# A change to a kernel

A Trainium2 kernel in Tile for eight cores. Each change is traced through the code before it is run; then its result is given, and at the end why.

## The inputs

From the reference program:

~~~python
kernel_name = 'mk_macaron_d1_jaxref_r8_884b83'
~~~

The reference program's inputs, by name, type and shape, before any split over the cores:

~~~text
L0_attn_hidden_states: bfloat16 [8, 512, 128]
L0_attn_Wq: bfloat16 [128, 128]
L0_attn_bq: bfloat16 [128]
L0_attn_Wk: bfloat16 [128, 128]
L0_attn_bk: bfloat16 [128]
L0_attn_Wv: bfloat16 [128, 128]
L0_attn_bv: bfloat16 [128]
L0_attn_Wo: bfloat16 [128, 128]
L0_attn_bo: bfloat16 [128]
L0_attn_memory_keys: bfloat16 [1, 4096, 128]
L0_attn_memory_values: bfloat16 [1, 4096, 128]
L0_attn_memory_age: bfloat16 [1, 4096]
L0_ffn_gate_w: bfloat16 [8, 128]
L0_ffn_expert_bias: bfloat16 [8]
L0_ffn_w_up: bfloat16 [8, 176, 128]
L0_ffn_w_down: bfloat16 [8, 128, 176]
L0_ffn_shared_w_up: bfloat16 [176, 128]
L0_ffn_shared_w_down: bfloat16 [128, 176]
~~~

## The kernel

This version passes the check below.

~~~python
import concourse.tile as tile
from concourse import bass, mybir
from concourse.masks import make_identity
F32 = mybir.dt.float32
BF = mybir.dt.bfloat16
ACTF = mybir.ActivationFunctionType
ALU = mybir.AluOpType
AX = mybir.AxisListType
P = 128
NT = 4
D = 128
NU = 14
MC = 32
SCALE = 128.0 ** -0.5
def input_shard_spec():
    return {"L0_attn_hidden_states": (("core_a", "core_b", "hbm"), None, None)}
def kernel(tc, ins, outs):
    nc = tc.nc
    out = outs[0]
    groups = [(0, 2), (2, 2)]
    x_in = ins["L0_attn_hidden_states"]
    with (
        tc.sbuf_pool(name="const", bufs=1) as cst,
        tc.sbuf_pool(name="work", bufs=2) as wk,
        tc.psum_pool(name="ps", bufs=1) as ps,
    ):
        xt = cst.tile([P, NT, D], BF, name="xt")
        nc.sync.dma_start(out=xt[:], in_=x_in[0].rearrange("(p t) d -> p t d", p=P))
        wuA = cst.tile([P, 8, D], BF, name="wuA")
        nc.scalar.dma_start(out=wuA[:], in_=ins["L0_ffn_w_up"][:, 0:128, :].rearrange("e h d -> h e d"))
        gw = cst.tile([8, D], BF, name="gw")
        nc.sync.dma_start(out=gw[:], in_=ins["L0_ffn_gate_w"][:, :])
        wsu = cst.tile([88, 2, D], BF, name="wsu")
        nc.sync.dma_start(out=wsu[:], in_=ins["L0_ffn_shared_w_up"].rearrange("(p c) d -> p c d", c=2))
        wuB = cst.tile([P, 4, D], BF, name="wuB")
        nc.gpsimd.memset(wuB[:], 0.0)
        wu2 = ins["L0_ffn_w_up"][:, 128:176, :].rearrange("(k a) h d -> a h k d", a=2)
        for a in range(2):
            nc.scalar.dma_start(out=wuB[64 * a:64 * a + 48, :, :], in_=wu2[a])
        wd = cst.tile([P, 8, 176], BF, name="wd")
        nc.sync.dma_start(out=wd[:], in_=ins["L0_ffn_w_down"].rearrange("e d h -> d e h"))
        wsd = cst.tile([P, 176], BF, name="wsd")
        nc.scalar.dma_start(out=wsd[:], in_=ins["L0_ffn_shared_w_down"][:, :])
        eb = cst.tile([P, 8], BF, name="eb")
        nc.scalar.dma_start(out=eb[:], in_=ins["L0_ffn_expert_bias"][:].unsqueeze(0).to_broadcast([P, 8]))
        kk = cst.tile([P, MC, D], BF, name="kk")
        nc.sync.dma_start(out=kk[:], in_=ins["L0_attn_memory_keys"][0].rearrange("(p c) d -> p c d", c=MC))
        wq = cst.tile([P, D], BF, name="wq")
        bq = cst.tile([P, 1], BF, name="bq")
        wo = cst.tile([P, D], BF, name="wo")
        bo = cst.tile([P, D], BF, name="bo")
        vv = cst.tile([P, MC, 130], BF, name="vv")
        nc.sync.dma_start(out=vv[:, :, 0:128], in_=ins["L0_attn_memory_values"][0].rearrange("(p c) d -> p c d", c=MC))
        ident = cst.tile([P, P], BF, name="ident")
        make_identity(nc, ident[:])
        nc.gpsimd.dma_start(out=wq[:], in_=ins["L0_attn_Wq"][:, :])
        nc.gpsimd.dma_start(out=wo[:], in_=ins["L0_attn_Wo"][:, :])
        nc.gpsimd.dma_start(out=bq[:], in_=ins["L0_attn_bq"][:].unsqueeze(1))
        nc.gpsimd.dma_start(out=bo[:], in_=ins["L0_attn_bo"][:].unsqueeze(0).to_broadcast([P, D]))
        junk = cst.tile([P, 512], BF, name="junk")
        mhalf = cst.tile([P, NT], F32, name="mhalf")
        avgm = cst.tile([P, P], BF, name="avgm")
        cen = cst.tile([P, P], BF, name="cen")
        ones = cst.tile([P, P], BF, name="ones")
        selk = cst.tile([64, 9], BF, name="selk")
        sel = cst.tile([64, 9, P], BF, name="sel")
        gT = cst.tile([P, 8], BF, name="gT")
        S8 = cst.tile([P, 8], F32, name="S8")
        wuT = cst.tile([P, NU, P], BF, name="wuT")
        wdT = cst.tile([P, NU, D], BF, name="wdT")
        wdB = cst.tile([P, 4, 2, 64], BF, name="wdB")
        wqT = cst.tile([P, D], BF, name="wqT")
        woT = cst.tile([P, D], BF, name="woT")
        kT = cst.tile([P, MC, P], BF, name="kT")
        shift = cst.tile([P, 1], F32, name="shift")
        RX1 = cst.tile([P, NT, 2, 32], BF, name="RX1")
        RX2 = {}
        for i in range(len(groups)):
            RX2[i] = cst.tile([P, groups[i][1], 2, 32], BF, name=f"RX2_{i}")
        V, A, G = nc.vector, nc.scalar, nc.gpsimd
        def mm(o, l, r, start=True, stop=True):
            nc.tensor.matmul(out=o, lhsT=l, rhs=r, start=start, stop=stop, skip_group_check=True)
        def tpose(o, i, n=P):
            nc.tensor.transpose(o, i, ident[0:n, 0:n])
        def psum(name, shape, dt, tag):
            return ps.tile(shape, dt, name=name, tag=tag, bufs=2 if tag in ("sc", "up") else 1)
        qT = {}
        x1, x1b, x2, o3 = {}, {}, {}, {}
        def ln_stats(src, n, nm):
            st = wk.tile([P, n, 6], F32, name="st" + nm, tag="st")
            mv = wk.tile([P, n, 2], F32, name="mv" + nm, tag="mv")
            rs = wk.tile([P, n, 1], F32, name="rs" + nm, tag="rs")
            for t in range(n):
                V.bn_stats(st[:, t, :], src[:, t, :])
            for t in range(n):
                V.bn_aggr(mv[:, t, :], st[:, t, :])
            V.tensor_scalar(out=rs[:], in0=mv[:, :, 1:2], scalar1=1e-5, scalar2=None, op0=ALU.add)
            G.tensor_tensor(out=rs[:], in0=rs[:], in1=mhalf[:, 0:n].unsqueeze(2), op=ALU.pow)
            return mv, rs
        def ln_T(src, n, nm, tag):
            mv, rs = ln_stats(src, n, nm)
            yield
            xn = wk.tile([P, n, D], BF, name="xn" + nm, tag="xn")
            for t in range(n):
                V.tensor_scalar(out=xn[:, t, :], in0=src[:, t, :], scalar1=mv[:, t, 0:1], scalar2=rs[:, t, :],
                                op0=ALU.subtract, op1=ALU.mult)
            yield
            pt = psum("xp" + nm, [P, n, P], BF, tag)
            for t in range(n):
                tpose(pt[:, t, :], xn[:, t, :])
            xT = wk.tile([P, n * P], BF, name="xT" + nm, tag="xT")
            V.tensor_copy(xT[:].rearrange("p (t k) -> p t k", t=n), pt[:])
            yield xT
        def pre(i):
            n = groups[i][1]
            N = n * P
            nm = f"a{i}"
            xT = None
            for xT in ln_T(x1[i], n, nm, "dn"):
                yield
            qp = psum("qp" + nm, [P, N], F32, "dn")
            mm(qp[:], wqT[:], xT[:])
            qT[i] = wk.tile([P, N], BF, name="qT" + nm, tag="qT")
            V.tensor_scalar(out=qT[i][:], in0=qp[:], scalar1=bq[:, 0:1], scalar2=None, op0=ALU.add)
            yield
        def make_shift(i):
            sp = psum("smp", [P, 512], F32, "sc")
            mm(sp[:], qT[i][:, 0:P], kT[:, 0:4, :].rearrange("p a b -> p (a b)"))
            mx = wk.tile([P, 1], BF, name="mx", tag="mx")
            V.reduce_max(mx[:], sp[:], axis=AX.X)
            mp = psum("mp", [P, 1], F32, "dn")
            mm(mp[:], avgm[:], mx[:])
            V.tensor_copy(shift[:], mp[:])
        def att(i):
            n = groups[i][1]
            N = n * P
            nm = f"a{i}"
            per = 1024 // N
            S = MC // per
            av = None
            prs = {}
            for s in range(S + 2):
                if s < S:
                    sc = psum("sc" + nm, [P, per, N], F32, "sc")
                    for j in range(per):
                        mm(sc[:, j, :], kT[:, s * per + j, :], qT[i][:])
                    prs[s] = wk.tile([P, per, N], BF, name="pr" + nm, tag="pr", bufs=4)
                    A.activation(out=prs[s][:], in_=sc[:], func=ACTF.Exp, bias=shift[:, 0:1], scale=SCALE)
                if s >= 2:
                    if av is None:
                        av = psum("av" + nm, [P, n, 129], F32, "av")
                    for j in range(per):
                        c = (s - 2) * per + j
                        for t in range(n):
                            mm(av[:, t, :], prs[s - 2][:, j, t * P:(t + 1) * P], vv[:, c, 0:129], start=(c == 0 and t == 0), stop=(c == MC - 1))
                yield
            rc = wk.tile([P, n, 1], F32, name="rc" + nm, tag="rc")
            V.reciprocal(rc[:], av[:, :, 128:129])
            mo = wk.tile([P, n, D], BF, name="mo" + nm, tag="mo")
            V.tensor_tensor(out=mo[:], in0=av[:, :, 0:128], in1=rc[:].to_broadcast([P, n, D]), op=ALU.mult)
            yield
            mp2 = psum("mT" + nm, [P, n, P], BF, "av")
            for t in range(n):
                tpose(mp2[:, t, :], mo[:, t, :])
            moT = wk.tile([P, n, P], BF, name="moT" + nm, tag="moT")
            V.tensor_copy(moT[:], mp2[:])
            yield
            op = psum("op" + nm, [P, n, D], F32, "av")
            for t in range(n):
                mm(op[:, t, :], moT[:, t, :], woT[:])
            x2[i] = cst.tile([P, n, D], F32, name=f"x2_{i}")
            V.tensor_tensor(out=x2[i][:], in0=op[:], in1=x1b[i][:], op=ALU.add)
            yield
        def gate2(i, act):
            n = groups[i][1]
            N = n * P
            nm = f"g{i}"
            xT = None
            for xT in ln_T(x2[i], n, nm, "up"):
                yield None
            lg = psum("lg" + nm, [P, n, 8], F32, "up")
            for t in range(n):
                mm(lg[:, t, :], xT[:, t * P:(t + 1) * P], gT[:])
            th = wk.tile([P, n, 8], F32, name="th" + nm, tag="th")
            A.activation(out=th[:], in_=lg[:], func=ACTF.Tanh, scale=0.5)
            yield None
            sg = wk.tile([P, n, 8], F32, name="sg" + nm, tag="sg")
            V.tensor_scalar(out=sg[:], in0=th[:], scalar1=0.5, scalar2=0.5, op0=ALU.mult, op1=ALU.add)
            bi = wk.tile([P, n, 8], F32, name="bi" + nm, tag="bi")
            V.tensor_tensor(out=bi[:], in0=sg[:], in1=eb[:].unsqueeze(1).to_broadcast([P, n, 8]), op=ALU.add)
            m8 = wk.tile([P, n, 8], F32, name="m8" + nm, tag="m8")
            for t in range(n):
                V.max(out=m8[:, t, :], in_=bi[:, t, :])
            for t in range(n):
                V.scalar_tensor_tensor(out=RX2[i][:, t, :, 0:8], in0=bi[:, t, :].unsqueeze(1).to_broadcast([P, 2, 8]),
                                       scalar=m8[:, t, 1:2], in1=sg[:, t, :].unsqueeze(1).to_broadcast([P, 2, 8]),
                                       op0=ALU.is_ge, op1=ALU.mult)
            yield None
            gp = psum("gp" + nm, [64, N], BF, "up")
            for t in range(n):
                tpose(gp[:, t * P:(t + 1) * P], RX2[i][:, t, :, :].rearrange("p a b -> p (a b)"))
            gr = wk.tile([64, N], BF, name="gr" + nm, tag="gr")
            V.tensor_copy(gr[:], gp[:])
            yield (xT[:], xT[:], gr[:])
        def ffn(nm, n, xs, xc, gr, utag, act_relu, pool_sq, fin):
            N = n * P
            U = 512 // N
            xg = wk.tile([P, 8, N], BF, name="xg" + nm, tag="xg")
            h = wk.tile([P, NU, N], BF, name="h" + nm, tag="h")
            dn = None
            todo, sqs = [], []
            cnt = [0]
            nd = [0]
            def bcast(o, e):
                r0 = 32 * (e % 2)
                mm(o, sel[r0:r0 + 32, e, :], gr[r0:r0 + 32, :])
            def evac(u, lo, m, rows):
                r = wk.tile([P, m, N], BF, name="r" + nm, tag="r", bufs=4)
                k = cnt[0]
                cnt[0] += 1
                on_act = k in act_relu
                if on_act:
                    A.activation(out=r[0:rows], in_=u[0:rows], func=ACTF.Relu)
                else:
                    V.tensor_scalar(out=r[0:rows], in0=u[0:rows], scalar1=0.0, scalar2=None, op0=ALU.max)
                def sq():
                    (G if k in pool_sq else V).tensor_tensor(out=h[0:rows, lo:lo + m, :], in0=r[0:rows], in1=r[0:rows], op=ALU.mult)
                if on_act or k in pool_sq:
                    sqs.append(sq)
                else:
                    sq()
                todo.append((lo, m, rows))
            def flush_sq():
                while sqs:
                    sqs.pop(0)()
            def downs(keep):
                nonlocal dn
                while len(todo) > keep:
                    lo, m, rows = todo.pop(0)
                    if dn is None:
                        dn = psum("dn" + nm, [P, n, D], F32, "dn")
                    for c in range(lo, lo + m):
                        for t in range(n):
                            mm(dn[:, t, :], h[0:rows, c, t * P:(t + 1) * P], wdT[0:rows, c, :], start=(nd[0] == 0), stop=(nd[0] == NU * n - 1))
                            nd[0] += 1
            if xs is None:
                xst = wk.tile([P, N], BF, name="xs" + nm, tag="xs")
                b = psum("bs" + nm, [P, N], F32, "up")
                bcast(b[:], 8)
                V.tensor_tensor(out=xst[:], in0=b[:], in1=xc, op=ALU.mult)
                xs = xst[:]
            Q = 8 // (2 * U)
            def scale(q):
                E0 = 2 * U * q
                xq = xg[:, E0:E0 + 2 * U, :].rearrange("p (j i) n -> p i j n", i=2)
                bt = [psum(f"b{k}" + nm, [P, U, N], F32, "up") for k in range(2)]
                for j in range(U):
                    for k in range(2):
                        bcast(bt[k][:, j, :], E0 + 2 * j + k)
                for k in range(2):
                    V.tensor_tensor(out=xq[:, k], in0=bt[k][:], in1=xc.unsqueeze(1).to_broadcast([P, U, N]), op=ALU.mult)
            scale(0)
            us = psum("us" + nm, [P, 2, N], F32, utag)
            for c in range(2):
                mm(us[0:88, c, :], wuT[:, 12 + c, 0:88], xs)
            evac(us, 12, 2, 88)
            yield
            for q in range(Q):
                E0 = 2 * U * q
                for c in range(E0, E0 + 2 * U, U):
                    u = psum("u" + nm, [P, U, N], F32, utag)
                    for k in range(U):
                        mm(u[:, k, :], wuT[:, c + k, :], xg[:, c + k, :])
                    flush_sq()
                    evac(u, c, U, P)
                    downs(2)
                    yield
                if q + 1 < Q:
                    scale(q + 1)
                u = psum("v" + nm, [P, U, N], F32, utag)
                for k in range(U):
                    m = E0 // 2 + k
                    for a in range(2):
                        mm(u[64 * a:64 * a + 64, k, :], wuT[:, 8 + m, 64 * a:64 * a + 64], xg[:, 2 * m + a, :])
                flush_sq()
                evac(u, 8 + E0 // 2, U, P)
                downs(2)
                yield
            flush_sq()
            while todo:
                downs(len(todo) - 1)
                if todo:
                    yield
            fin(dn)
            yield
        def fin1(i):
            t0, n = groups[i]
            def f(dn):
                x1[i] = cst.tile([P, n, D], F32, name=f"x1_{i}")
                V.scalar_tensor_tensor(out=x1[i][:], in0=dn[:], scalar=0.5, in1=xt[:, t0:t0 + n, :], op0=ALU.mult, op1=ALU.add)
                x1b[i] = cst.tile([P, n, D], F32, name=f"x1b_{i}")
                G.tensor_tensor(out=x1b[i][:], in0=x1[i][:], in1=bo[:].unsqueeze(1).to_broadcast([P, n, D]), op=ALU.add)
            return f
        def fin2(i):
            n = groups[i][1]
            def f(dn):
                o3[i] = cst.tile([P, n, D], BF, name=f"o3_{i}")
                V.scalar_tensor_tensor(out=o3[i][:], in0=dn[:], scalar=0.5, in1=x2[i][:], op0=ALU.mult, op1=ALU.add)
            return f
        def run(*gens):
            live = [list(g) if isinstance(g, tuple) else [g, 1] for g in gens]
            while live:
                for g in list(live):
                    for _ in range(g[1]):
                        try:
                            next(g[0])
                        except StopIteration:
                            live.remove(g)
                            break
        def step(g, k=1):
            for _ in range(k):
                try:
                    next(g)
                except StopIteration:
                    return
        ET = mybir.EngineType
        with tc.manual_schedule(engines={ET.PE, ET.Activation, ET.DVE, ET.Pool}):
            V.memset(junk[:], 1.0)
            V.memset(mhalf[:], -0.5)
            V.memset(avgm[:], -SCALE / P)
            V.memset(ones[:], 1.0)
            V.memset(RX1[:], 0.0)
            G.memset(wdB[:], 0.0)
            for i in RX2:
                G.memset(RX2[i][:], 0.0)
            G.memset(vv[:, :, 128:130], 1.0)
            V.tensor_tensor(out=selk[:], in0=ident[0:64, 0:9], in1=ident[0:64, 9:18], op=ALU.add)
            V.tensor_scalar(out=cen[:], in0=ident[:], scalar1=-1.0 / P, scalar2=None, op0=ALU.add)
            V.tensor_tensor(out=selk[:], in0=selk[:], in1=ident[0:64, 32:41], op=ALU.add)
            V.tensor_tensor(out=selk[:], in0=selk[:], in1=ident[0:64, 41:50], op=ALU.add)
            A.copy(sel[:], selk[:].unsqueeze(2).to_broadcast([64, 9, P]))
            wm = psum("wm", [P, 512], F32, "dn")
            for k in range(4):
                mm(wm[:], junk[:, 0:P], junk[:])
            xp = psum("xp", [P, NT, P], BF, "up")
            for t in range(NT):
                tpose(xp[:, t, :], xt[:, t, :])
            mv, rs = None, None
            st = wk.tile([P, NT, 6], F32, name="st1", tag="st1")
            mv = wk.tile([P, NT, 2], F32, name="mv1", tag="mv1")
            rg = wk.tile([P, NT, 9], F32, name="rg1", tag="rg1")
            for t in range(NT):
                V.bn_stats(st[:, t, :], xt[:, t, :])
            for t in range(NT):
                V.bn_aggr(mv[:, t, :], st[:, t, :])
            V.tensor_scalar(out=rg[:, :, 8:9], in0=mv[:, :, 1:2], scalar1=1e-5, scalar2=None, op0=ALU.add)
            G.tensor_tensor(out=rg[:, :, 8:9], in0=rg[:, :, 8:9], in1=mhalf[:].unsqueeze(2), op=ALU.pow)
            xT1 = cst.tile([P, NT * P], BF, name="xT1")
            V.tensor_copy(xT1[:].rearrange("p (t k) -> p t k", t=NT), xp[:])
            t0 = psum("ptg", [P, 512], BF, "up")
            tpose(t0[:, 0:8], gw[:], 8)
            V.tensor_copy(gT[:], t0[:, 0:8])
            xcp = psum("xcp", [P, NT * P], F32, "av")
            mm(xcp[:], cen[:], xT1[:])
            xc1 = cst.tile([P, NT * P], F32, name="xc1")
            A.copy(xc1[:], xcp[:])
            t1 = psum("pts", [P, 8], F32, "up")
            mm(t1[:], ones[:], gT[:])
            V.tensor_copy(S8[:], t1[:])
            lg = psum("lg1", [P, NT, 8], F32, "up")
            for t in range(NT):
                mm(lg[:, t, :], xT1[:, t * P:(t + 1) * P], gT[:])
            nl = wk.tile([P, NT, 8], F32, name="nl1", tag="nl1")
            V.tensor_tensor(out=nl[:], in0=S8[:].unsqueeze(1).to_broadcast([P, NT, 8]), in1=mv[:, :, 0:1].to_broadcast([P, NT, 8]), op=ALU.mult)
            V.tensor_tensor(out=nl[:], in0=lg[:], in1=nl[:], op=ALU.subtract)
            rsb = rg[:, :, 8:9].to_broadcast([P, NT, 8])
            pu = psum("pu", [P, 16, P], BF, "sc")
            for c in range(8):
                tpose(pu[:, c, :], wuA[:, c, :])
            for c in range(2):
                tpose(pu[:, 12 + c, 0:88], wsu[:, c, :], 88)
            for c in range(4):
                tpose(pu[:, 8 + c, :], wuB[:, c, :])
            V.tensor_tensor(out=nl[:], in0=nl[:], in1=rsb, op=ALU.mult)
            th = wk.tile([P, NT, 8], F32, name="th1", tag="th1")
            A.activation(out=th[:], in_=nl[:], func=ACTF.Tanh, scale=0.5)
            A.copy(wuT[:, 0:8, :], pu[:, 0:8, :])
            sg = wk.tile([P, NT, 8], F32, name="sg1", tag="sg1")
            V.tensor_scalar(out=sg[:], in0=th[:], scalar1=0.5, scalar2=0.5, op0=ALU.mult, op1=ALU.add)
            bi = wk.tile([P, NT, 8], F32, name="bi1", tag="bi1")
            V.tensor_tensor(out=bi[:], in0=sg[:], in1=eb[:].unsqueeze(1).to_broadcast([P, NT, 8]), op=ALU.add)
            V.tensor_tensor(out=sg[:], in0=sg[:], in1=rsb, op=ALU.mult)
            m8 = wk.tile([P, NT, 8], F32, name="m81", tag="m81")
            for t in range(NT):
                V.max(out=m8[:, t, :], in_=bi[:, t, :])
            V.tensor_tensor(out=bi[:], in0=bi[:], in1=m8[:, :, 1:2].to_broadcast([P, NT, 8]), op=ALU.is_ge)
            V.tensor_tensor(out=rg[:, :, 0:8], in0=bi[:], in1=sg[:], op=ALU.mult)
            rb = rg[:].unsqueeze(2).to_broadcast([P, NT, 2, 9])
            V.tensor_copy(RX1[:, :, :, 0:9], rb)
            V.tensor_tensor(out=RX1[:, :, :, 9:18], in0=rb, in1=RX1[:, :, :, 0:9], op=ALU.subtract)
            gp = psum("gp1", [64, NT * P], BF, "up")
            for t in range(NT):
                tpose(gp[:, t * P:(t + 1) * P], RX1[:, t, :, :].rearrange("p a b -> p (a b)"))
            gr1 = cst.tile([64, NT * P], BF, name="gr1")
            V.tensor_copy(gr1[:], gp[:])
            V.tensor_copy(wuT[:, 12:14, 0:88], pu[:, 12:14, 0:88])
            V.tensor_copy(wuT[:, 8:12, :], pu[:, 8:12, :])
            G.tensor_copy(wdB[:, :, :, 0:48], wd[:, :, 128:176].rearrange("d (k a) h -> d k a h", a=2))
            def prep_down():
                pd = psum("pd", [P, 16, P], BF, "sc")
                wsdf = wsd[:].rearrange("d (p c) -> d c p", c=2)
                for c in range(8):
                    tpose(pd[:, c, :], wd[:, c, 0:128])
                A.copy(wdT[:, 0:8, :], pd[:, 0:8, :])
                for c in range(2):
                    tpose(pd[0:88, 12 + c, :], wsdf[:, c, :])
                for c in range(4):
                    tpose(pd[:, 8 + c, :], wdB[:, c, :, :].rearrange("d a h -> d (a h)"))
                V.tensor_copy(wdT[0:88, 12:14, :], pd[0:88, 12:14, :])
                V.tensor_copy(wdT[:, 8:12, :], pd[:, 8:12, :])
            def prep_k():
                tq = psum("ptq", [P, 2, P], BF, "av")
                tpose(tq[:, 0, :], wq[:])
                tpose(tq[:, 1, :], wo[:])
                A.copy(wqT[:], tq[:, 0, :])
                A.copy(woT[:], tq[:, 1, :])
                for hh in range(2):
                    pk = psum("pk", [P, 16, P], BF, "sc")
                    for k in range(2):
                        for c in range(8):
                            tpose(pk[:, 8 * k + c, :], kk[:, hh * 16 + 8 * k + c, :])
                        o = kT[:, hh * 16 + 8 * k:hh * 16 + 8 * k + 8, :]
                        if k == 0:
                            V.tensor_copy(o, pk[:, 0:8, :])
                        else:
                            A.copy(o, pk[:, 8:16, :])
                        yield
            def f1(i, utag, act_relu, pool_sq):
                t0, n = groups[i]
                cs = slice(t0 * P, (t0 + n) * P)
                return ffn(f"f{i}", n, None, xc1[:, cs], gr1[:, cs], utag, act_relu, pool_sq, fin1(i))
            ALL = set(range(20))
            g0 = f1(0, "up", ALL, {1, 4})
            step(g0, 1)
            prep_down()
            run(g0, (prep_k(), 1))
            p0 = pre(0)
            f1b = f1(1, "up", {0, 1, 2}, {1, 4})
            run(p0, (f1b, 1)) if False else None
            step(p0, 1)
            step(f1b, 1)
            step(p0, 1)
            step(f1b, 1)
            step(p0, 2)
            make_shift(0)
            step(f1b, 1)
            a0 = att(0)
            step(a0, 1)
            for k in range(5):
                step(a0, 1)
                step(f1b, 2)
            step(f1b, 20)
            p1 = pre(1)
            for k in range(4):
                step(a0, 1)
                step(p1, 1)
            a1 = att(1)
            step(a1, 2)
            step(a0, 20)
            z0 = None
            gg = gate2(0, None)
            for k in range(20):
                try:
                    z0 = next(gg) or z0
                except StopIteration:
                    break
                if k % 2:
                    step(a1, 1)
            f2a = ffn("g0", groups[0][1], z0[0], z0[1], z0[2], "up", {0}, {1, 4}, fin2(0))
            for k in range(4):
                step(a1, 1)
                step(f2a, 2)
            step(a1, 20)
            gg = gate2(1, None)
            z1 = None
            for k in range(20):
                try:
                    z1 = next(gg) or z1
                except StopIteration:
                    break
                step(f2a, 1)
            step(f2a, 30)
            f2b = ffn("g1", groups[1][1], z1[0], z1[1], z1[2], "sc", ALL, {1, 4}, fin2(1))
            step(f2b, 40)
        ev = [cst.tile([P, 8, n, D], BF, name=f"ev{i}") for i, (t0, n) in enumerate(groups)]
        with tc.collective(replica_groups=[list(range(8))], shared_outs=[e[:] for e in ev], sems=len(groups)) as cc:
            for i in range(len(groups)):
                cc.remote_dma_broadcast_einops(ev[i][:].rearrange("p r t d -> p r (t d)"), o3[i][:].rearrange("p t d -> p (t d)"),
                                               remote_sem=cc.sems[i], repeat="R p f -> S p R f")
            for i in range(len(groups)):
                cc.wait_inc(cc.sems[i], 16, acquire=[ev[i][:]])
        of = out.rearrange("r (p t) d -> p r t d", p=P)
        for i, (t0, n) in enumerate(groups):
            nc.sync.dma_start(out=of[:, :, t0:t0 + n, :], in_=ev[i][:])
~~~

## The check

Each version is built for the chip and then run in the instruction-level simulator with its race detector on. The run must end, and the outputs must be finite and agree with the reference within bounds. A version can fail by a data race, a semaphore race, a deadlock, NaN or inf, wrong values, a read of memory that it has not written, or a refusal by the build. The simulator fills memory that was never written with NaN and refuses most reads of bytes that still belong to an earlier tile. Tile gives a tile its slot at its first write; tiles of one tag take their slots in the order in which the code first writes them, while other ready work may be reordered; a deadlock over slots is found when the kernel is built. The race detector takes semaphore waits and drains, with what follows from them, as order. Queue order serves between TensorE's matmuls and transposes, except in the row-tile case below; on another engine it does not order a compute instruction's write after an earlier compute instruction's read, whatever the distance. It also counts as data races, when nothing orders them, two engines on one PSUM bank and 32-partition quadrant, reads included; two matmuls from different row tiles of one tiling mode into one bank and quadrant; and two Pool instructions in which different Q7 cores both read or both write the same 16 partitions, the cores being counted from each operand's start partition. A wait on an engine's compute instruction covers its earlier compute instructions. Most reads of SBUF or PSUM bytes last written under another tensor's name are refused, padding included.

## Change 1, to the kernel above

~~~diff
--- before.py
+++ after.py
@@ -17,7 +17,7 @@
 def kernel(tc, ins, outs):
     nc = tc.nc
     out = outs[0]
-    groups = [(0, 2), (2, 2)]
+    groups = [(0, 1), (1, 1), (2, 1), (3, 1)]
     x_in = ins["L0_attn_hidden_states"]
     with (
         tc.sbuf_pool(name="const", bufs=1) as cst,
@@ -30,22 +30,23 @@
         nc.scalar.dma_start(out=wuA[:], in_=ins["L0_ffn_w_up"][:, 0:128, :].rearrange("e h d -> h e d"))
         gw = cst.tile([8, D], BF, name="gw")
         nc.sync.dma_start(out=gw[:], in_=ins["L0_ffn_gate_w"][:, :])
+        eb = cst.tile([P, 8], BF, name="eb")
+        nc.sync.dma_start(out=eb[:], in_=ins["L0_ffn_expert_bias"][:].unsqueeze(0).to_broadcast([P, 8]))
         wsu = cst.tile([88, 2, D], BF, name="wsu")
         nc.sync.dma_start(out=wsu[:], in_=ins["L0_ffn_shared_w_up"].rearrange("(p c) d -> p c d", c=2))
         wuB = cst.tile([P, 4, D], BF, name="wuB")
-        nc.gpsimd.memset(wuB[:], 0.0)
+        nc.vector.memset(wuB[:], 0.0)
         wu2 = ins["L0_ffn_w_up"][:, 128:176, :].rearrange("(k a) h d -> a h k d", a=2)
         for a in range(2):
-            nc.scalar.dma_start(out=wuB[64 * a:64 * a + 48, :, :], in_=wu2[a])
+            nc.sync.dma_start(out=wuB[64 * a:64 * a + 48, :, :], in_=wu2[a])
+        wsd = cst.tile([P, 176], BF, name="wsd")
+        nc.sync.dma_start(out=wsd[:], in_=ins["L0_ffn_shared_w_down"][:, :])
         wd = cst.tile([P, 8, 176], BF, name="wd")
         nc.sync.dma_start(out=wd[:], in_=ins["L0_ffn_w_down"].rearrange("e d h -> d e h"))
-        wsd = cst.tile([P, 176], BF, name="wsd")
-        nc.scalar.dma_start(out=wsd[:], in_=ins["L0_ffn_shared_w_down"][:, :])
-        eb = cst.tile([P, 8], BF, name="eb")
-        nc.scalar.dma_start(out=eb[:], in_=ins["L0_ffn_expert_bias"][:].unsqueeze(0).to_broadcast([P, 8]))
+        wq = cst.tile([P, D], BF, name="wq")
+        nc.sync.dma_start(out=wq[:], in_=ins["L0_attn_Wq"][:, :])
         kk = cst.tile([P, MC, D], BF, name="kk")
         nc.sync.dma_start(out=kk[:], in_=ins["L0_attn_memory_keys"][0].rearrange("(p c) d -> p c d", c=MC))
-        wq = cst.tile([P, D], BF, name="wq")
         bq = cst.tile([P, 1], BF, name="bq")
         wo = cst.tile([P, D], BF, name="wo")
         bo = cst.tile([P, D], BF, name="bo")
@@ -53,7 +54,7 @@
         nc.sync.dma_start(out=vv[:, :, 0:128], in_=ins["L0_attn_memory_values"][0].rearrange("(p c) d -> p c d", c=MC))
         ident = cst.tile([P, P], BF, name="ident")
         make_identity(nc, ident[:])
-        nc.gpsimd.dma_start(out=wq[:], in_=ins["L0_attn_Wq"][:, :])
+        tiny = cst.tile([P, 8], F32, name="tiny")
         nc.gpsimd.dma_start(out=wo[:], in_=ins["L0_attn_Wo"][:, :])
         nc.gpsimd.dma_start(out=bq[:], in_=ins["L0_attn_bq"][:].unsqueeze(1))
         nc.gpsimd.dma_start(out=bo[:], in_=ins["L0_attn_bo"][:].unsqueeze(0).to_broadcast([P, D]))
@@ -116,19 +117,22 @@
             N = n * P
             nm = f"a{i}"
             xT = None
-            for xT in ln_T(x1[i], n, nm, "dn"):
-                yield
-            qp = psum("qp" + nm, [P, N], F32, "dn")
+            for xT in ln_T(x1[i], n, nm, "up"):
+                yield
+            qp = psum("qp" + nm, [P, N], F32, "up")
             mm(qp[:], wqT[:], xT[:])
             qT[i] = wk.tile([P, N], BF, name="qT" + nm, tag="qT")
             V.tensor_scalar(out=qT[i][:], in0=qp[:], scalar1=bq[:, 0:1], scalar2=None, op0=ALU.add)
             yield
+            if i == 0:
+                make_shift(i)
+                yield
         def make_shift(i):
-            sp = psum("smp", [P, 512], F32, "sc")
-            mm(sp[:], qT[i][:, 0:P], kT[:, 0:4, :].rearrange("p a b -> p (a b)"))
+            sp = psum("smp", [P, 256], F32, "up")
+            mm(sp[:], qT[i][:, 0:P], kT[:, 0:2, :].rearrange("p a b -> p (a b)"))
             mx = wk.tile([P, 1], BF, name="mx", tag="mx")
             V.reduce_max(mx[:], sp[:], axis=AX.X)
-            mp = psum("mp", [P, 1], F32, "dn")
+            mp = psum("mp", [P, 1], F32, "up")
             mm(mp[:], avgm[:], mx[:])
             V.tensor_copy(shift[:], mp[:])
         def att(i):
@@ -159,13 +163,13 @@
             mo = wk.tile([P, n, D], BF, name="mo" + nm, tag="mo")
             V.tensor_tensor(out=mo[:], in0=av[:, :, 0:128], in1=rc[:].to_broadcast([P, n, D]), op=ALU.mult)
             yield
-            mp2 = psum("mT" + nm, [P, n, P], BF, "av")
+            mp2 = psum("mT" + nm, [P, n, P], BF, "up")
             for t in range(n):
                 tpose(mp2[:, t, :], mo[:, t, :])
             moT = wk.tile([P, n, P], BF, name="moT" + nm, tag="moT")
             V.tensor_copy(moT[:], mp2[:])
             yield
-            op = psum("op" + nm, [P, n, D], F32, "av")
+            op = psum("op" + nm, [P, n, D], F32, "up")
             for t in range(n):
                 mm(op[:, t, :], moT[:, t, :], woT[:])
             x2[i] = cst.tile([P, n, D], F32, name=f"x2_{i}")
@@ -259,7 +263,9 @@
                         bcast(bt[k][:, j, :], E0 + 2 * j + k)
                 for k in range(2):
                     V.tensor_tensor(out=xq[:, k], in0=bt[k][:], in1=xc.unsqueeze(1).to_broadcast([P, U, N]), op=ALU.mult)
+            yield
             scale(0)
+            yield
             us = psum("us" + nm, [P, 2, N], F32, utag)
             for c in range(2):
                 mm(us[0:88, c, :], wuT[:, 12 + c, 0:88], xs)
@@ -325,66 +331,70 @@
                     return
         ET = mybir.EngineType
         with tc.manual_schedule(engines={ET.PE, ET.Activation, ET.DVE, ET.Pool}):
+            V.memset(tiny[:], 0.0)
+            A.activation(out=tiny[:], in_=tiny[:], func=ACTF.Tanh)
             V.memset(junk[:], 1.0)
             V.memset(mhalf[:], -0.5)
-            V.memset(avgm[:], -SCALE / P)
             V.memset(ones[:], 1.0)
             V.memset(RX1[:], 0.0)
-            G.memset(wdB[:], 0.0)
-            for i in RX2:
-                G.memset(RX2[i][:], 0.0)
-            G.memset(vv[:, :, 128:130], 1.0)
+            V.memset(wdB[:], 0.0)
+            V.memset(avgm[:], -SCALE / P)
             V.tensor_tensor(out=selk[:], in0=ident[0:64, 0:9], in1=ident[0:64, 9:18], op=ALU.add)
             V.tensor_scalar(out=cen[:], in0=ident[:], scalar1=-1.0 / P, scalar2=None, op0=ALU.add)
             V.tensor_tensor(out=selk[:], in0=selk[:], in1=ident[0:64, 32:41], op=ALU.add)
             V.tensor_tensor(out=selk[:], in0=selk[:], in1=ident[0:64, 41:50], op=ALU.add)
-            A.copy(sel[:], selk[:].unsqueeze(2).to_broadcast([64, 9, P]))
             wm = psum("wm", [P, 512], F32, "dn")
-            for k in range(4):
-                mm(wm[:], junk[:, 0:P], junk[:])
+            def warm(k, w=512):
+                for _ in range(k):
+                    mm(wm[:, 0:w], junk[:, 0:P], junk[:, 0:w])
+            warm(4)
             xp = psum("xp", [P, NT, P], BF, "up")
             for t in range(NT):
                 tpose(xp[:, t, :], xt[:, t, :])
-            mv, rs = None, None
             st = wk.tile([P, NT, 6], F32, name="st1", tag="st1")
             mv = wk.tile([P, NT, 2], F32, name="mv1", tag="mv1")
             rg = wk.tile([P, NT, 9], F32, name="rg1", tag="rg1")
+            xT1 = cst.tile([P, NT * P], BF, name="xT1")
+            A.copy(xT1[:].rearrange("p (t k) -> p t k", t=NT), xp[:])
             for t in range(NT):
                 V.bn_stats(st[:, t, :], xt[:, t, :])
             for t in range(NT):
                 V.bn_aggr(mv[:, t, :], st[:, t, :])
             V.tensor_scalar(out=rg[:, :, 8:9], in0=mv[:, :, 1:2], scalar1=1e-5, scalar2=None, op0=ALU.add)
             G.tensor_tensor(out=rg[:, :, 8:9], in0=rg[:, :, 8:9], in1=mhalf[:].unsqueeze(2), op=ALU.pow)
-            xT1 = cst.tile([P, NT * P], BF, name="xT1")
-            V.tensor_copy(xT1[:].rearrange("p (t k) -> p t k", t=NT), xp[:])
+            for i in RX2:
+                G.memset(RX2[i][:], 0.0)
+            G.memset(vv[:, :, 128:130], 1.0)
             t0 = psum("ptg", [P, 512], BF, "up")
             tpose(t0[:, 0:8], gw[:], 8)
             V.tensor_copy(gT[:], t0[:, 0:8])
+            t1 = psum("pts", [P, 8], F32, "up")
+            mm(t1[:], ones[:], gT[:])
+            V.tensor_copy(S8[:], t1[:])
+            nl = wk.tile([P, NT, 8], F32, name="nl1", tag="nl1")
+            V.tensor_tensor(out=nl[:], in0=S8[:].unsqueeze(1).to_broadcast([P, NT, 8]), in1=mv[:, :, 0:1].to_broadcast([P, NT, 8]), op=ALU.mult)
+            lg = psum("lg1", [P, NT, 8], F32, "up")
+            for t in range(NT):
+                mm(lg[:, t, :], xT1[:, t * P:(t + 1) * P], gT[:])
             xcp = psum("xcp", [P, NT * P], F32, "av")
             mm(xcp[:], cen[:], xT1[:])
             xc1 = cst.tile([P, NT * P], F32, name="xc1")
             A.copy(xc1[:], xcp[:])
-            t1 = psum("pts", [P, 8], F32, "up")
-            mm(t1[:], ones[:], gT[:])
-            V.tensor_copy(S8[:], t1[:])
-            lg = psum("lg1", [P, NT, 8], F32, "up")
-            for t in range(NT):
-                mm(lg[:, t, :], xT1[:, t * P:(t + 1) * P], gT[:])
-            nl = wk.tile([P, NT, 8], F32, name="nl1", tag="nl1")
-            V.tensor_tensor(out=nl[:], in0=S8[:].unsqueeze(1).to_broadcast([P, NT, 8]), in1=mv[:, :, 0:1].to_broadcast([P, NT, 8]), op=ALU.mult)
             V.tensor_tensor(out=nl[:], in0=lg[:], in1=nl[:], op=ALU.subtract)
             rsb = rg[:, :, 8:9].to_broadcast([P, NT, 8])
             pu = psum("pu", [P, 16, P], BF, "sc")
             for c in range(8):
                 tpose(pu[:, c, :], wuA[:, c, :])
+            V.tensor_tensor(out=nl[:], in0=nl[:], in1=rsb, op=ALU.mult)
+            th = wk.tile([P, NT, 8], F32, name="th1", tag="th1")
+            A.activation(out=th[:], in_=nl[:], func=ACTF.Tanh, scale=0.5)
+            A.copy(sel[:], selk[:].unsqueeze(2).to_broadcast([64, 9, P]))
+            A.copy(wuT[:, 0:8, :], pu[:, 0:8, :])
             for c in range(2):
                 tpose(pu[:, 12 + c, 0:88], wsu[:, c, :], 88)
             for c in range(4):
                 tpose(pu[:, 8 + c, :], wuB[:, c, :])
-            V.tensor_tensor(out=nl[:], in0=nl[:], in1=rsb, op=ALU.mult)
-            th = wk.tile([P, NT, 8], F32, name="th1", tag="th1")
-            A.activation(out=th[:], in_=nl[:], func=ACTF.Tanh, scale=0.5)
-            A.copy(wuT[:, 0:8, :], pu[:, 0:8, :])
+            warm(3)
             sg = wk.tile([P, NT, 8], F32, name="sg1", tag="sg1")
             V.tensor_scalar(out=sg[:], in0=th[:], scalar1=0.5, scalar2=0.5, op0=ALU.mult, op1=ALU.add)
             bi = wk.tile([P, NT, 8], F32, name="bi1", tag="bi1")
@@ -398,107 +408,106 @@
             rb = rg[:].unsqueeze(2).to_broadcast([P, NT, 2, 9])
             V.tensor_copy(RX1[:, :, :, 0:9], rb)
             V.tensor_tensor(out=RX1[:, :, :, 9:18], in0=rb, in1=RX1[:, :, :, 0:9], op=ALU.subtract)
-            gp = psum("gp1", [64, NT * P], BF, "up")
+            V.tensor_copy(wuT[:, 12:14, 0:88], pu[:, 12:14, 0:88])
+            gp = psum("gp1", [64, NT * P], BF, "dn")
+            gr1 = cst.tile([64, NT * P], BF, name="gr1")
             for t in range(NT):
                 tpose(gp[:, t * P:(t + 1) * P], RX1[:, t, :, :].rearrange("p a b -> p (a b)"))
-            gr1 = cst.tile([64, NT * P], BF, name="gr1")
-            V.tensor_copy(gr1[:], gp[:])
-            V.tensor_copy(wuT[:, 12:14, 0:88], pu[:, 12:14, 0:88])
-            V.tensor_copy(wuT[:, 8:12, :], pu[:, 8:12, :])
-            G.tensor_copy(wdB[:, :, :, 0:48], wd[:, :, 128:176].rearrange("d (k a) h -> d k a h", a=2))
+            V.tensor_copy(gr1[:, 0:P], gp[:, 0:P])
             def prep_down():
-                pd = psum("pd", [P, 16, P], BF, "sc")
-                wsdf = wsd[:].rearrange("d (p c) -> d c p", c=2)
+                V.tensor_copy(wuT[:, 8:12, :], pu[:, 8:12, :])
+                pd = psum("pd", [P, 8, P], BF, "av")
                 for c in range(8):
                     tpose(pd[:, c, :], wd[:, c, 0:128])
-                A.copy(wdT[:, 0:8, :], pd[:, 0:8, :])
+                A.copy(wdT[:, 0:8, :], pd[:])
+                yield
+                V.tensor_copy(gr1[:, P:], gp[:, P:])
+                V.tensor_copy(wdB[:, :, :, 0:48], wd[:, :, 128:176].rearrange("d (k a) h -> d k a h", a=2))
+                wsdf = wsd[:].rearrange("d (p c) -> d c p", c=2)
+                pd = psum("pd", [P, 8, P], BF, "av")
                 for c in range(2):
-                    tpose(pd[0:88, 12 + c, :], wsdf[:, c, :])
+                    tpose(pd[0:88, c, :], wsdf[:, c, :])
                 for c in range(4):
-                    tpose(pd[:, 8 + c, :], wdB[:, c, :, :].rearrange("d a h -> d (a h)"))
-                V.tensor_copy(wdT[0:88, 12:14, :], pd[0:88, 12:14, :])
-                V.tensor_copy(wdT[:, 8:12, :], pd[:, 8:12, :])
+                    tpose(pd[:, 4 + c, :], wdB[:, c, :, :].rearrange("d a h -> d (a h)"))
+                V.tensor_copy(wdT[0:88, 12:14, :], pd[0:88, 0:2, :])
+                V.tensor_copy(wdT[:, 8:12, :], pd[:, 4:8, :])
+                yield
             def prep_k():
                 tq = psum("ptq", [P, 2, P], BF, "av")
                 tpose(tq[:, 0, :], wq[:])
                 tpose(tq[:, 1, :], wo[:])
-                A.copy(wqT[:], tq[:, 0, :])
-                A.copy(woT[:], tq[:, 1, :])
-                for hh in range(2):
-                    pk = psum("pk", [P, 16, P], BF, "sc")
-                    for k in range(2):
-                        for c in range(8):
-                            tpose(pk[:, 8 * k + c, :], kk[:, hh * 16 + 8 * k + c, :])
-                        o = kT[:, hh * 16 + 8 * k:hh * 16 + 8 * k + 8, :]
-                        if k == 0:
-                            V.tensor_copy(o, pk[:, 0:8, :])
-                        else:
-                            A.copy(o, pk[:, 8:16, :])
-                        yield
+                V.tensor_copy(wqT[:], tq[:, 0, :])
+                V.tensor_copy(woT[:], tq[:, 1, :])
+                yield
+                for k in range(4):
+                    pk = psum("pk", [P, 8, P], BF, "av")
+                    for c in range(8):
+                        tpose(pk[:, c, :], kk[:, 8 * k + c, :])
+                    o = kT[:, 8 * k:8 * k + 8, :]
+                    if k % 2 == 0:
+                        V.tensor_copy(o, pk[:])
+                    else:
+                        A.copy(o, pk[:])
+                    yield
             def f1(i, utag, act_relu, pool_sq):
                 t0, n = groups[i]
                 cs = slice(t0 * P, (t0 + n) * P)
-                return ffn(f"f{i}", n, None, xc1[:, cs], gr1[:, cs], utag, act_relu, pool_sq, fin1(i))
+                yield from ffn(f"f{i}", n, None, xc1[:, cs], gr1[:, cs], utag, act_relu, pool_sq, fin1(i))
+            z = {}
+            def gt(i):
+                for r in gate2(i, None):
+                    if r is not None:
+                        z[i] = r
+                    yield
+            def f2(i, utag, act_relu, pool_sq):
+                yield from ffn(f"g{i}", groups[i][1], z[i][0], z[i][1], z[i][2], utag, act_relu, pool_sq, fin2(i))
             ALL = set(range(20))
-            g0 = f1(0, "up", ALL, {1, 4})
-            step(g0, 1)
-            prep_down()
-            run(g0, (prep_k(), 1))
-            p0 = pre(0)
-            f1b = f1(1, "up", {0, 1, 2}, {1, 4})
-            run(p0, (f1b, 1)) if False else None
-            step(p0, 1)
-            step(f1b, 1)
-            step(p0, 1)
-            step(f1b, 1)
-            step(p0, 2)
-            make_shift(0)
-            step(f1b, 1)
-            a0 = att(0)
-            step(a0, 1)
-            for k in range(5):
-                step(a0, 1)
-                step(f1b, 2)
-            step(f1b, 20)
-            p1 = pre(1)
-            for k in range(4):
-                step(a0, 1)
-                step(p1, 1)
-            a1 = att(1)
-            step(a1, 2)
-            step(a0, 20)
-            z0 = None
-            gg = gate2(0, None)
-            for k in range(20):
+            ev = []
+            def plan(gen, start, dt, need=None):
+                ev.append((start, dt, gen, need))
+            PQ = {1}
+            plan(f1(0, "sc", ALL, PQ), 8.0, 0.5)
+            plan(prep_down(), 8.6, 0.9)
+            plan(prep_k(), 10.8, 0.8)
+            plan(pre(0), 12.5, 0.8, (x1, 0))
+            plan(f1(1, "up", ALL, PQ), 12.6, 0.5)
+            plan(att(0), 17.0, 1.2, (qT, 0))
+            plan(pre(1), 17.1, 0.9, (x1, 1))
+            plan(f1(2, "up", ALL, PQ), 17.2, 0.6)
+            plan(att(1), 23.0, 1.2, (qT, 1))
+            plan(pre(2), 22.5, 0.9, (x1, 2))
+            plan(f1(3, "up", ALL, PQ), 22.6, 0.5)
+            plan(gt(0), 26.5, 0.6, (x2, 0))
+            plan(att(2), 29.0, 1.2, (qT, 2))
+            plan(pre(3), 28.5, 0.9, (x1, 3))
+            plan(f2(0, "up", ALL, PQ), 30.1, 0.5, (z, 0))
+            plan(gt(1), 32.5, 0.6, (x2, 1))
+            plan(att(3), 35.0, 1.2, (qT, 3))
+            plan(f2(1, "up", ALL, PQ), 36.0, 0.5, (z, 1))
+            plan(gt(2), 38.5, 0.6, (x2, 2))
+            plan(f2(2, "up", ALL, PQ), 42.3, 0.5, (z, 2))
+            plan(gt(3), 46.0, 0.3, (x2, 3))
+            plan(f2(3, "sc", ALL, PQ), 48.3, 0.5, (z, 3))
+            import heapq
+            hq = [(t0, k, dt, gen, need) for k, (t0, dt, gen, need) in enumerate(ev)]
+            heapq.heapify(hq)
+            while hq:
+                t0, k, dt, gen, need = heapq.heappop(hq)
+                if need is not None and need[1] not in need[0]:
+                    heapq.heappush(hq, (t0 + 0.25, k, dt, gen, need))
+                    continue
                 try:
-                    z0 = next(gg) or z0
+                    next(gen)
                 except StopIteration:
-                    break
-                if k % 2:
-                    step(a1, 1)
-            f2a = ffn("g0", groups[0][1], z0[0], z0[1], z0[2], "up", {0}, {1, 4}, fin2(0))
-            for k in range(4):
-                step(a1, 1)
-                step(f2a, 2)
-            step(a1, 20)
-            gg = gate2(1, None)
-            z1 = None
-            for k in range(20):
-                try:
-                    z1 = next(gg) or z1
-                except StopIteration:
-                    break
-                step(f2a, 1)
-            step(f2a, 30)
-            f2b = ffn("g1", groups[1][1], z1[0], z1[1], z1[2], "sc", ALL, {1, 4}, fin2(1))
-            step(f2b, 40)
-        ev = [cst.tile([P, 8, n, D], BF, name=f"ev{i}") for i, (t0, n) in enumerate(groups)]
-        with tc.collective(replica_groups=[list(range(8))], shared_outs=[e[:] for e in ev], sems=len(groups)) as cc:
+                    continue
+                heapq.heappush(hq, (t0 + dt, k, dt, gen, need))
+        evt = [cst.tile([P, 8, n, D], BF, name=f"ev{i}") for i, (t0, n) in enumerate(groups)]
+        with tc.collective(replica_groups=[list(range(8))], shared_outs=[e[:] for e in evt], sems=len(groups)) as cc:
             for i in range(len(groups)):
-                cc.remote_dma_broadcast_einops(ev[i][:].rearrange("p r t d -> p r (t d)"), o3[i][:].rearrange("p t d -> p (t d)"),
+                cc.remote_dma_broadcast_einops(evt[i][:].rearrange("p r t d -> p r (t d)"), o3[i][:].rearrange("p t d -> p (t d)"),
                                                remote_sem=cc.sems[i], repeat="R p f -> S p R f")
             for i in range(len(groups)):
-                cc.wait_inc(cc.sems[i], 16, acquire=[ev[i][:]])
+                cc.wait_inc(cc.sems[i], 16, acquire=[evt[i][:]])
         of = out.rearrange("r (p t) d -> p r t d", p=P)
         for i, (t0, n) in enumerate(groups):
-            nc.sync.dma_start(out=of[:, :, t0:t0 + n, :], in_=ev[i][:])
+            nc.sync.dma_start(out=of[:, :, t0:t0 + n, :], in_=evt[i][:])
~~~

### Trace

1. Hunks in order.
 - `groups` becomes four groups with n=1, so N=128.
 - The loads move between queues. `eb`, `wsd`, `wq` and `wuB` go to SP, the `wuB` memset goes to Vector, and a new tile `tiny` appears.
 - `pre` and `make_shift` move from tags "dn"/"sc" to "up". The shift sample shrinks to 256 keys, and `pre(0)` now calls `make_shift`.
 - `att` takes `mT` and `op` from "up".
 - `ffn` gains two yields around `scale(0)`.
 - The prologue is reordered: `warm`, the `xT1` copy on Activation, a late `sel` copy, `gp1` in "dn", `gr1` copied in two parts.
 - `prep_down` becomes a generator using one-bank `pd` tiles in "av". `prep_k` uses one-bank `pk` tiles in "av".
 - A heap of planned times decides the emission order. The output tiles are renamed `evt`.

2. PSUM size. The largest "sc" tile is `pu`, [128,16,128] bf16 = 4096 B, or `sc`, [P,8,128] fp32 = 4096 B: two banks, times two bufs, is 4. "up" peaks at [P,4,128] fp32 = 2048 B, times two, is 2. "dn" and "av" (`pd` = 8·128·2 = 2048 B) take 1 each. The total is 8 banks, exactly what the Trainium skill gives per partition.

3. Prologue operands. `tiny` is memset by V before the in-place Tanh. `warm(3)` writes `wm` before `gp1` claims "dn", and `wm` has no reader. The "up" order is `xp`, `ptg`, `pts`, `lg`: `pts` needs the `xp` read by `A.copy(xT1...)`, emitted earlier, and `lg` needs the `gT` copy, also earlier. The Activation queue has `xT1`, `xc1`, Tanh, `sel`, `wuT`; Tanh waits on V, which waits on PE work already issued. `gp1` needs RX1, which needs that Tanh. No cycle appears.

4. ffn steps with U=512/128=4 and Q=8//8=1. s1 is `bs`/`xs` (or nothing for f2), s2 is `scale(0)`, s3 is `us`, s4 is c=0, s5 is c=4 with `downs(2)` popping (12,2,88), so `dn` is first written here. s6 is `v`, lo=8, m=0..3, xg index 2m+a reaching 7. s7 pops one block, s8 pops the last and calls `fin`. The matmuls number 14·1, so stop falls at nd=13. Each deferred square is flushed one step before its block is popped: us in s4, u0 in s5, u4 in s6, v in s7. That closes reads of unwritten `h`.

5. Does the late `gp` read collide with `dn` of f1(0)? f1(0) runs 8.0, 8.5, ..., with s5 at 10.0. `prep_down` runs at 8.6 and 9.5, and its second step holds `V.tensor_copy(gr1[:, P:], gp[:, P:])`. The read is emitted before the first write of `dn`. The last `pu` read is at 8.6, before "sc" needs a slot for `u` at 9.5. `wdT[0:88,12:14]` is written at 9.5, before the read at 10.0. `wuT[:,8:12]` is written at 8.6, before s6 at 10.5. All in order.

6. "av" during preparation: `pd`, `pd`, `tq` (10.8), and `pk` at 11.6, 12.4, 13.2, 14.0. Each is written and evacuated inside one step. The unwritten `pd` columns 2:4 and rows 88 up of columns 0:2 are not read.

7. `pre(0)` starts at 12.5; x1[0] exists from 11.5. Its steps are 12.5, 13.3, 14.1, 14.9 (`qT`) and 15.7 (`make_shift`). att(0) opens at 17.0, so `shift` is written first. kT[:,0:2] is written at 11.6. The shift is a common constant per softmax, cancelled by the 129th column, so 256 keys only change scaling; fp32 and bf16 exponents leave wide room.

8. Does "av" with one buffer overlap across attentions? S=32/8=4; `av` is first written at step 3 and last read at step 7. att(0): 19.4 to 24.2. att(1) starts at 23.0: 25.4 to 30.2. att(2): 31.4 to 36.2. att(3): 37.4 to 42.2. Each first write follows the prior last read by 1.2, so the slot chain has no cycle.

9. "dn" with one buffer: f1(1) 14.6–16.1, f1(2) 19.6–21.4, f1(3) 24.6–26.1. gt(0) is postponed from 26.5 to 26.75 because x2[0] appears at 26.6; z[0] comes at 29.75 and f2(0) uses dn 32.1–33.6. f2(1) 38.0–39.5, f2(2) 44.3–45.8, f2(3) after 48.3. No overlap, and no two ffns share `xg`/`h` time.

10. Two-buffer tags held across yields. `qT`: qT[2] is written at 25.2 and needs qT[0], last read at 20.6; qT[3] at 31.2 needs qT[1], last read at 26.6. `xT`: gt(0) writes at 27.95 and reads last in s3 at 31.1; pre(3) at 30.3 reuses pre(2)'s slot, free since 25.2; gt(1) writes at 33.95, after 31.1; gt(2) and gt(3) come later still. `pr` has four slots, each read two steps after its write. "up" and "sc" tiles all finish inside their step.

11. Row tiles. `bcast(bt[k][:, j, :], E0 + 2 * j + k)` gives parity k for every j, so bt[0] uses rows 0–31 and bt[1] rows 32–63, each in its own bank. In `v`, each start clears only `has_written` bits and nothing accumulates afterwards. The Trainium skill says the first_mm flag clears bits, not data, so earlier columns survive.

12. Pool work stays on SBUF from partition 0, so cores match. `wdB`'s memset and copy are both on Vector. `wuB` is zeroed before its two DMAs; rows 48:64 and 112:128 stay zero. Heap tuples carry unique k, so generators are never compared. `f2` reads `z` lazily. The renamed `evt` is used in every collective line; the bytes per row halve, and the wait of 16 per semaphore stays with one broadcast each. The internals of that increment are not printed.

13. Weighing: the riskiest new access is the late `gp` read against f1(0)'s `dn`, closed by 9.5 preceding 10.0; next is the `av` chain, closed by 24.2 before 25.4. No fault was found, so the forecast is that the version passes; residual doubt is on unprinted collective details and slot timing.

Verdict before the run: it passes the check (chance of passing: 86 in 100).

### Result

The version passed the check.

## Why change 1 passed

A near version deadlocked:

~~~text
concourse.bass_interp.DeadlockException: Deadlock detected!
Tile b1f0_274 (needed by I-276, InstMatmult from kernel.py::83) is waiting for a slot of tag 'up' of pool 'ps' (bufs=2); all of that tag's slots are held by b0f0_273, gp1_260.
If the tiles on a line above must be live at the same time, raise bufs= for their tag or give some of them another tag.
Core 0, ins I-277, InstMatmult from kernel.py::83 deadlocked waiting for instruction I-276, InstMatmult from kernel.py::83 to start in instruction I-277
Core 0, ins I-278, InstMatmult from kernel.py::83 deadlocked waiting for instruction I-277, InstMatmult from kernel.py::83 to start in instruction I-278
~~~

From that version to this one:

~~~diff
--- before.py
+++ after.py
@@ -164,5 +164,5 @@
             V.tensor_tensor(out=mo[:], in0=av[:, :, 0:128], in1=rc[:].to_broadcast([P, n, D]), op=ALU.mult)
             yield
-            mp2 = psum("mT" + nm, [P, n, P], BF, "av")
+            mp2 = psum("mT" + nm, [P, n, P], BF, "up")
             for t in range(n):
                 tpose(mp2[:, t, :], mo[:, t, :])
@@ -170,5 +170,5 @@
             V.tensor_copy(moT[:], mp2[:])
             yield
-            op = psum("op" + nm, [P, n, D], F32, "av")
+            op = psum("op" + nm, [P, n, D], F32, "up")
             for t in range(n):
                 mm(op[:, t, :], moT[:, t, :], woT[:])
@@ -410,5 +410,5 @@
             V.tensor_tensor(out=RX1[:, :, :, 9:18], in0=rb, in1=RX1[:, :, :, 0:9], op=ALU.subtract)
             V.tensor_copy(wuT[:, 12:14, 0:88], pu[:, 12:14, 0:88])
-            gp = psum("gp1", [64, NT * P], BF, "up")
+            gp = psum("gp1", [64, NT * P], BF, "dn")
             gr1 = cst.tile([64, NT * P], BF, name="gr1")
             for t in range(NT):
~~~

The easiest place to break is the late second read of `gp`. Its first quarter is copied at once, but `V.tensor_copy(gr1[:, P:], gp[:, P:])` sits in the second step of `prep_down`, planned at 9.5. Between them f1(0) runs `scale(0)` at 8.5, which needs two "up" slots at once for `bt[0]` and `bt[1]`.

The near version kept `gp1` in "up" (bufs=2). `b0f0_273` took one slot and `gp1_260` still held the other, so `b1f0_274` had none: the message names these three. The releasing copy is emitted later on Vector, behind the `xq` multiply that reads `bt[1]`. That multiply waits for the matmul, which waits for the slot, so the wait closes on itself. The cycle is read from the code; the message gives the holders. The other two changed lines, `mT` and `op` from "av" to "up", do not free the slots that the message names. By the code they remove a separate wait: att(0)'s `op` at 26.6 would need the one "av" slot while att(1)'s `av` holds it from 25.4 to 30.2.

Here `gp = psum("gp1", [64, NT * P], BF, "dn")` leaves both "up" slots to `scale(0)`. Tag "dn" has one slot: `wm` is finished with before, and the next user, f1(0)'s `dn`, is first written by `downs(2)` at 10.0, after the copy at 9.5.

The rule is Tile's: a slot is taken at first write and freed by the last access. The run settles nothing on a chip.

The trace in hindsight. Step 5 decided it: it found the late `gp` read at 9.5 and the first `dn` write at 10.0. It did not say what the move out of "up" prevents, namely `bt[1]` starved at 8.5.

One statement in step 10 is too wide: "“up” and “sc” tiles all finish inside their step". `pu`, tag "sc", is written in the prologue and last read by `V.tensor_copy(wuT[:, 8:12, :], pu[:, 8:12, :])` at 8.6, after f1(0)'s steps at 8.0 and 8.5. Step 5 itself covers that read, and the second "sc" slot serves `us` at 9.0.

The other times recount. The pass settles the doubts left in steps 12 and 13: the one about slot timing when the kernel is built, the one about the collective's count in the simulator only.

To carry over. When a read of a PSUM tile is deferred into a later generator step, check in emission order that no step in between needs every slot of that tile's tag.
